# A change to a kernel

A Trainium2 kernel in raw Bass for eight cores. Each change is traced through the code before it is run; then its result is given, and at the end why.

## The inputs

From the reference program:

~~~python
kernel_name = 'mk_adaln_d1_jaxref_2048_7e5292'
~~~

The reference program's inputs, by name, type and shape, before any split over the cores:

~~~text
L0_attn_x: float32 [8, 2048, 2048]
L0_attn_Wq: float32 [2048, 2048]
L0_attn_Wk: float32 [2048, 512]
L0_attn_Wv: float32 [2048, 512]
L0_attn_Wo: float32 [2048, 2048]
L0_ffn_gate_w: float32 [2048, 6144]
L0_ffn_up_w: float32 [2048, 6144]
L0_ffn_down_w: float32 [6144, 2048]
L0_ffn_gate_scale: float32 [6144]
L0_ffn_up_scale: float32 [6144]
L0_ffn_down_scale: float32 [2048]
L0_c: float32 [8, 2048]
L0_wmod: float32 [2048, 12288]
~~~

## The kernel

This version passes the check below. Parts that the changes do not touch are left out, as marked.

~~~python
import math
from contextlib import ExitStack
import numpy as np
import concourse.bass as bass
import concourse.mybir as mybir
from concourse.bass_utils import run_bass_kernel_spmd
F32 = mybir.dt.float32
BF16 = mybir.dt.bfloat16
F8 = mybir.dt.float8e4
AF = mybir.ActivationFunctionType
ALU = mybir.AluOpType
AX = mybir.AxisListType
D = 2048
T = 2048
NK = 16
H, HK, HD = 16, 4, 128
I = 6144
NM = 48
EPS = 1e-5
QSCALE = 1.0 / math.sqrt(HD)
BIG = 1e30
SA, CA, GA_, SB, CB, GB_ = range(6)
_CACHE = {}
MODS = [(v, s) for s in range(4) for v in (SB, CB)]
MOD_STEP = [0, 1, 2, 3, 4, 5, 7, 8]
WB_SEQ = [["wv"] + [("m",) + MODS[i] for i in range(6)] + ["wq2"]
          + [("m", GA_, s) for s in range(4)],
          ["wk", "wq1"] + [("m",) + MODS[i] for i in (6, 7)] + ["wq3"]]
def attention_plan():
    plan = [[] for _ in range(262)]
    def put(tiles, first, slots):
        n = 16 * len(tiles)
        for i in range(n):
            sl = plan[first + i * slots // n]
            tile, kc = tiles[i // 16], i % 16
            if sl and sl[-1][0] == tile:
                sl[-1][2] = kc + 1
            else:
                sl.append([tile, kc, kc + 1])
    for j in range(15):
        tiles = [("q", j + 1, r) for r in range(4)]
        if j in MOD_STEP:
            tiles.append(("m",) + MODS[MOD_STEP.index(j)])
        if j == 12:
            tiles.insert(2, ("m", GA_, 0))
        if j == 13:
            tiles.insert(1, ("m", GA_, 1))
        if j == 14:
            tiles.insert(0, ("m", GA_, 2))
        put(tiles, 16 * j, 16)
    put([("m", GA_, 3)] + [("wo", t) for t in range(4)], 240, 20)
    return plan
PLAN = attention_plan()
HEAD = ([("k", tt, kh) for tt in range(2) for kh in range(4)]
        + [("v", tc) for tc in range(8, 16)]
        + [("k", tt, kh) for tt in range(2, 4) for kh in range(4)])
SA_BEHIND = {("k", 0, 3): 0, ("k", 1, 1): 1, ("k", 1, 3): 2, ("v", 9): 3,
             ("v", 11): 4, ("v", 14): 5, ("k", 2, 1): 6, ("k", 3, 1): 7}
def dense_order():
    order = [("m", CA, s) for s in range(4)]
    order += [("v", tc) for tc in range(8)]
    for tile in HEAD:
        order.append(tile)
        if tile in SA_BEHIND:
            order.append(("sa", SA_BEHIND[tile]))
    order += [("b", 0), ("b", 1)]
    order += [("q", 0, r) for r in range(4)]
    for sl in PLAN:
        order += [tile for tile, lo, hi in sl if hi == 16]
    order += [("wo", t) for t in range(4, 64)]
    return order
ORDER = dense_order()
IDX = {key: i for i, key in enumerate(ORDER)}
# ... lines 74 to 77 left out
FF_ACC = {52 + 10 * s + i: (s, i) for s in range(4) for i in range(4)}
FF_MOD = {56: 0, 66: 1, 76: 2, 86: 3}
DN_LAG = [6 * tc // 8 for tc in range(8)]
NSL = 262
def pos(b):
    return (b + 2) % 4
def key_blocks(qc):
    return min(qc + 1, 5)
def build():
    nc = bass.Bass("TRN2", target_bir_lowering=False)
    stack = ExitStack()
    def dram(name, shape, dtype, kind):
        return nc.dram_tensor(name, shape, dtype, kind=kind).ap()
    xin = dram("x", [T, D], F32, "ExternalInput")
    wq = dram("wq", [D, H * HD], F32, "ExternalInput")
# ... lines 93 to 107 left out
    BASE, LIMIT = 16640, 229344
    def sb(name, shape, dtype, off):
        size = int(np.prod(shape[1:])) * mybir.dt.size(dtype)
        assert off % 32 == 0 and off + size <= LIMIT, (name, off, size)
        return nc.alloc_sbuf_tensor_at(name, shape, dtype, offset=off)
    O_S = BASE
    id_bf = sb("id_bf", [128, 128], BF16, O_S)
# ... lines 115 to 117 left out
    csil = sb("csil", [128, 16], F32, O_S + 1600)
    gsus = sb("gsus", [128, 96], F32, O_S + 1664)
    modc = sb("modc", [128, 4, 16], F32, O_S + 2048)
    bn = sb("bn", [128, 2, 24], F32, O_S + 2304)
    mv = sb("mv", [128, 32, 2], F32, O_S + 2496)
    vare = sb("vare", [128, 32], F32, O_S + 2752)
    sd = sb("sd", [128, 32], F32, O_S + 2880)
    rstd = sb("rstd", [128, 32], F32, O_S + 3008)
    negmax = sb("negmax", [128, 2], F32, O_S + 3136)
    esum = sb("esum", [128, 2], F32, O_S + 3168)
    rsum = sb("rsum", [128, 2], F32, O_S + 3200)
    junk = sb("junk", [128, 2, 128], F32, O_S + 3232)
    bias = sb("bias", [128, 2, 4], F32, O_S + 4256)
    O_C = O_S + 4608
    csib = sb("csib", [128, 16, 128], BF16, O_C)
    wot = sb("wot", [128, 2, 512], F32, O_C)
    gacc = sb("gacc", [128, 512], F32, O_C)
    ones = sb("ones", [128, 128], F32, O_C + 2048)
    O_H = O_C + 4096
# ... lines 137 to 139 left out
    O_A = O_H + 65536
    at = sb("at", [128, 4, 16, 512], BF16, O_A)
    O_K = O_A + 65536
    k_fm = [sb("k_fm%d" % g, [128, T], BF16, off) for g, off in
            enumerate((O_A + 45056, O_A + 61440, O_K + 4096, O_K + 12288))]
# ... lines 145 to 152 left out
    O_B = O_K + 16384
    wb = sb("wb", [128, 2, 16, 512], BF16, O_B)
# ... lines 155 to 157 left out
    O_Q = O_B + 32768
    q_fm = sb("q_fm", [128, 2, 4, 512], BF16, O_Q)
    s_p = sb("s_p", [128, 3, 640], BF16, O_Q + 8192)
    s_pt = sb("s_pt", [128, 2, 5, 4, 128], BF16, O_Q + 12032)
    h2st = sb("h2st", [128, 3, 512], BF16, O_Q + 16384)
    sy = sb("sy", [128, 2, 512], BF16, O_Q + 19456)
    h2b = [sb("h2b0", [128, 16, 512], BF16, O_B),
           sb("h2b1", [128, 16, 512], BF16, O_Q)]
    wa = [sb("wa%d" % i, [128, 16, 512], BF16, off) for i, off in
          enumerate((O_Q, O_H + 49152, O_H + 32768, O_K))]
    sah = sb("sah", [128, 2, 16, 256], BF16, O_Q)
    xs = [sb("xs%d" % i, [128, D], F32, O_A + 16384 * i + 4096) for i in range(2)]
    wq0 = [sb("wq0%d" % i, [128, 8, 512], BF16, O_A + 16384 * i + 4096)
           for i in range(2)]
    xh_at = [O_A + 16384 * (2 + i // 3) + 4096 * (i % 3) for i in range(6)]
    xh_at += [O_A, O_A + 16384]
    xh1 = [sb("xh1%d" % i, [128, D], BF16, xh_at[i]) for i in range(8)]
    sarep = sb("sarep", [128, 16, 128], BF16, O_A + 32768 + 4096)
    xh2 = [sb("xh2%d" % b, [128, 4, D], BF16, off) for b, off in
           enumerate((O_Q, O_A + 32768, O_A + 49152, O_A))]
    d8 = [sb("d8%d" % i, [128, 8, 512], F8, O_B + 16384 + 4096 * i)
          for i in range(4)]
    d8.append(sb("d84", [128, 8, 512], F8, O_C))
    d8 += [sb("d8%d" % i, [128, 8, 512], F8, O_A + 49152 + 4096 * (i - 5))
           for i in range(5, 8)]
    PSf = nc.alloc_psum_tensor("PSf", [128, 4096], F32)
    def bank(i, w=512):
        return PSf[:, 512 * i:512 * i + w]
    def sem(name):
        return stack.enter_context(nc.semaphore(name))
    d_c = sem("d_c")
    d_k = sem("d_k")
    d_m = sem("d_m")
    d_x = [sem("d_x%d" % i) for i in range(2)]
    d_wa = [sem("d_wa%d" % i) for i in range(4)]
    d_sah = [sem("d_sah%d" % i) for i in range(2)]
    d_wq0 = sem("d_wq0")
    d_wb = [sem("d_wb%d" % i) for i in range(2)]
    d_wo = [sem("d_wo%d" % i) for i in range(4)]
    d_ws = sem("d_ws")
# ... lines 198 to 203 left out
    d_h2 = [sem("d_h2%d" % i) for i in range(2)]
    d_yx = [sem("d_yx%d" % i) for i in range(2)]
    d_y = [sem("d_y%d" % i) for i in range(2)]
    c_sil = sem("c_sil")
    c_rep = sem("c_rep")
    dv = sem("dv")
    ln_var = sem("ln_var")
    ln_sd = sem("ln_sd")
    ln_rs = sem("ln_rs")
    ln_xh = sem("ln_xh")
    ln_mm = sem("ln_mm")
    ln_ea = sem("ln_ea")
    ln_ed = sem("ln_ed")
    l2_mm = sem("l2_mm")
    l2_ev = sem("l2_ev")
    mod_c = sem("mod_c")
    sa_rep = sem("sa_rep")
    bias_c = sem("bias_c")
    hs_d = sem("hs_d")
    kb_d = sem("kb_d")
    kb_p = sem("kb_p")
    dt_mm = sem("dt_mm")
    dt_fr = [sem("dt_fr%d" % i) for i in range(2)]
    at_qk = sem("at_qk")
# ... lines 228 to 246 left out
    dn_ev = sem("dn_ev")
    dn_y = sem("dn_y")
    def slab(w, c0, n=512):
        return w[:, c0:c0 + n].rearrange("(c p) n -> p c n", p=128)
    def done(*tile):
        return IDX[tile] + 1
    def landed(*what):
        key = what[0] if len(what) == 1 else what
        for slot in range(2):
            if key in WB_SEQ[slot]:
                return slot, 16 * (WB_SEQ[slot].index(key) + 1)
    def x1_landed(e):
        e.wait_ge(d_x1[0], 96)
        e.wait_ge(d_x1[1], 80)
        e.wait_ge(d_x1[2], 80)
    def sync_program(e):
        e.dma_start(cvec[:, :], c_p).then_inc(d_c, 16)
        e.dma_start(gsus[:, :], gu_p).then_inc(d_c, 16)
        for n in range(16):
            if n >= 2:
                e.wait_ge(ln_xh, n - 1)
            e.dma_start(xs[n % 2][:, :],
                        xin[n * 128:(n + 1) * 128, :]).then_inc(d_x[n % 2], 16)
        def load_x(tc):
            e.dma_start(x1c[tc % 3][:, :], xin[tc * 128:(tc + 1) * 128, :]
                        ).then_inc(d_xr[tc % 3], 16)
        def store_h2(i):
            e.wait_ge(l2_ev, i + 1)
            i -= 32
            e.dma_start(h2s[:, i // 16, i % 16, :],
                        h2st[:, i % 3, :]).then_inc(d_hs[i % 3], 16)
        e.wait_ge(dt_mm, done("q", 15, 3))
        load_x(0)
        load_x(1)
        e.wait_ge(at_av, 64)
        load_x(2)
        for w in range(64):
            tc = w // 4
            if w % 4 == 3:
# ... lines 286 to 288 left out
                if 1 <= tc and tc + 2 < 16:
                    e.wait_ge(d_x1[(tc - 1) % 3], 16 * ((tc - 1) // 3 + 1))
                    e.wait_ge(ln_xh, 16 + tc)
                    load_x(tc + 2)
            if w in LN2_WO:
# ... lines 294 to 298 left out
        x1_landed(e)
        e.wait_ge(ln_xh, 32)
        for s in range(4):
            e.dma_start(ds_b[:, s, :], ds_p[:, s * 512:(s + 1) * 512]
# ... lines 303 to 311 left out
            def load_yx(t):
                g = 32 * f + t
                s, tok = t // 8, f * 1024 + t % 8 * 128
                if g >= 2:
                    e.wait_ge(dn_y, g - 1)
                e.dma_start(yx[:, g % 2, :],
                            x1s[tok:tok + 128, s * 512:(s + 1) * 512]
                            ).then_inc(d_yx[g % 2], 16)
# ... lines 320 to 331 left out
    def gpsimd_program(e):
        e.dma_start(id_bf[:, :], ident).then_inc(d_k, 16)
        e.dma_start(s_mask[:, :, :], mask).then_inc(d_m, 16)
        def load_ca(s):
            e.dma_start(wa[s][:, :, :], slab(wmod, CA * D + s * 512)
                        ).then_inc(d_wa[s], 16)
        def load_sa(i):
            if i < 2:
                e.wait_ge(dt_mm, done("m", CA, 0))
            else:
                e.wait_ge(dt_mm, done("sa", i - 2))
            e.dma_start(sah[:, i % 2, :, :], slab(wmod, SA * D + i * 256, 256)
                        ).then_inc(d_sah[i % 2], 16)
        def load_wb(slot, w, c0):
            e.dma_start(wb[:, slot, :, :], slab(w, c0)).then_inc(d_wb[slot], 16)
        def load_mod(v, s):
            load_wb(landed("m", v, s)[0], wmod, v * D + s * 512)
# ... lines 349 to 352 left out
        for i in range(5):
            load_sa(i)
        e.wait_ge(ln_xh, 16)
        for i in range(2):
            e.dma_start(wq0[i][:, :, :], wq[1024 * i:1024 * (i + 1), 0:512]
                        .rearrange("(c p) n -> p c n", p=128)).then_inc(d_wq0, 16)
        for i in range(5, 8):
            load_sa(i)
        e.wait_ge(bias_c, 2)
        load_mod(*MODS[0])
        load_wb(1, wq, 512)
        for g in range(1, 4):
            e.tensor_scalar(k_fm[g][:, :], k_fm[g][:, :], bias[:, 1, g:g + 1], None,
                            ALU.add).then_inc(kb_p, 1)
        for i in range(1, 3):
            e.wait_ge(dt_mm, done("m", *MODS[i - 1]))
            load_mod(*MODS[i])
        for i in range(3, 6):
            e.wait_ge(dt_mm, done("m", *MODS[i - 1]))
            load_mod(*MODS[i])
        e.wait_ge(dt_mm, done("m", *MODS[5]))
        load_wb(0, wq, 1024)
        e.wait_ge(dt_mm, done("q", 7, 3))
        load_mod(*MODS[6])
        e.wait_ge(dt_mm, done("m", *MODS[6]))
        load_mod(*MODS[7])
        e.wait_ge(dt_mm, done("m", *MODS[7]))
        load_wb(1, wq, 1536)
        for s in range(4):
            if s == 0:
                e.wait_ge(dt_mm, done("q", 11, 3))
            else:
                e.wait_ge(dt_mm, done("m", GA_, s - 1))
            load_mod(GA_, s)
            e.wait_ge(dt_mm, done("q", 12 + s, 3))
            e.dma_start(wos[:, s, :, :], slab(wo, s * 512)).then_inc(d_wo[s], 16)
        def load_gu(n):
            p = n % 12
            e.dma_start(gu8[:, n % 2, 0, :, :], slab(gw, p * 512)).then_inc(
                d_gu[n % 2], 16)
            e.dma_start(gu8[:, n % 2, 1, :, :], slab(uw, p * 512)).then_inc(
                d_gu[n % 2], 16)
        def load_d8(n):
            s, pc = n % 24 // 6, n % 6
            o = n - 8
            if o >= 0:
                if o % 6 == 5:
                    e.wait_ge(dn_mm, 8 * (o // 6 + 1))
                else:
                    e.wait_ge(dn_pc, 5 * (o // 6) + o % 6 + 1)
            e.dma_start(d8[n % 8][:, :, :],
                        dw[pc * 1024:(pc + 1) * 1024, s * 512:(s + 1) * 512]
                        .rearrange("(c p) n -> p c n", p=128)).then_inc(
                            d_d8[n % 8], 16)
        def load_gb(s):
            e.dma_start(ws[:, :, :], slab(wmod, GB_ * D + s * 512)).then_inc(d_ws, 16)
# ... lines 409 to 438 left out
    def tensor_program(e):
        def four(dst, chunks, dc):
            for c in range(4):
                mm = e.transpose(dst.bitcast(BF16)[:, c * 128:(c + 1) * 128],
                                 chunks[c][:, dc * 128:(dc + 1) * 128], id_bf[:, :])
            return mm
        def ln1_tile(L):
            b, dc = LN1[L]
            if dc == 0:
                e.wait_ge(ln_xh, 4 * (b + 1))
            if L >= 4:
                e.wait_ge(ln_ea if L % 2 == 0 else ln_ed, L // 2 - 1)
            k = b % 2 * 4
            four(bank(L % 4), xh1[k:k + 4], dc).then_inc(ln_mm, 1)
        def ln2_tile(i, base):
            b, dc = i // 16, i % 16
            if dc == 0:
                e.wait_ge(ln_xh, 20 + 4 * b)
            if i >= 4:
                e.wait_ge(l2_ev, i - 3)
            four(bank(base + i % 4), [xh2[b][:, c, :] for c in range(4)], dc
                 ).then_inc(l2_mm, 1)
        def dense(tile, lo=0, hi=16):
            t = IDX[tile]
            out = bank(6 + t % 2)
            if lo == 0 and t >= 2:
                e.wait_ge(dt_fr[t % 2], t // 2)
            if tile[0] == "m" and tile[1] == CA:
                s = tile[2]
                e.wait_ge(d_wa[s], 16)
                for kc in range(16):
                    mm = e.matmul(out, csib[:, kc, :], wa[s][:, kc, :],
                                  start=(kc == 0), stop=(kc == 15))
            elif tile[0] == "m":
                slot, count = landed(*tile)
                if lo == 0:
                    e.wait_ge(d_wb[slot], count)
                for kc in range(lo, hi):
                    mm = e.matmul(out, csib[:, kc, :], wb[:, slot, kc, :],
                                  start=(kc == 0), stop=(kc == 15))
            elif tile[0] == "sa":
                i = tile[1]
                e.wait_ge(d_sah[i % 2], 16 * (i // 2 + 1))
                for kc in range(16):
                    mm = e.matmul(bank(6 + t % 2, 256), csib[:, kc, :],
                                  sah[:, i % 2, kc, :],
                                  start=(kc == 0), stop=(kc == 15))
            elif tile[0] == "b":
                for kc in range(16):
                    mm = e.matmul(out, sarep[:, kc, :], wb[:, tile[1], kc, :],
                                  start=(kc == 0), stop=(kc == 15))
            elif tile[0] == "v":
                tc = tile[1]
                if tc == 0:
                    e.wait_ge(d_wb[0], 16)
                if tc % 4 == 0:
                    e.wait_ge(ln_ea, 8 * (tc // 4 + 1))
# ... lines 496 to 501 left out
            elif tile[0] == "k":
                tt, kh = tile[1:]
                if tile == ("k", 0, 0):
                    e.wait_ge(d_wb[1], 16)
                for kc in range(16):
                    mm = e.matmul(out, wb[:, 1, kc, kh * 128:(kh + 1) * 128],
                                  h[:, tt, kc, :],
                                  start=(kc == 0), stop=(kc == 15))
            elif tile[0] == "q":
                j, r = tile[1:]
                g, tt = j // 4, j % 4
                if lo == 0 and r == 0:
                    if j == 0:
                        e.wait_ge(d_wq0, 32)
                    if g == 0:
                        e.wait_ge(hs_d, 16 * (tt + 1))
                    elif tt == 0:
                        slot, count = landed("wq%d" % g)
                        e.wait_ge(d_wb[slot], count)
                for kc in range(lo, hi):
                    w = wq0[kc // 8][:, kc % 8, :] if g == 0 else wb[:, g % 2, kc, :]
# ... lines 523 to 532 left out
                                          tc % 4 * 128:(tc % 4 + 1) * 128],
                                  wos[:, s, kc, :],
                                  start=(kc == 0), stop=(kc == 15))
            if hi == 16:
                mm.then_inc(dt_mm, 1)
        e.wait_ge(d_k, 16)
        e.wait_ge(c_rep, 1)
        dense(("m", CA, 0))
        for s in range(1, 4):
            dense(("m", CA, s))
            for L in range(8 if s == 1 else 4):
                ln1_tile(L if s == 1 else 4 * s + L)
        for tc in range(8):
            dense(("v", tc))
            if tc < 4:
                for L in range(16 + 4 * tc, 20 + 4 * tc):
                    ln1_tile(L)
        for tile in HEAD:
            dense(tile)
            if tile in SA_BEHIND:
                dense(("sa", SA_BEHIND[tile]))
            if tile[:2] == ("k", 1):
                for L in range(32 + 4 * tile[2], 36 + 4 * tile[2]):
                    ln1_tile(L)
            if tile[0] == "v" and tile[1] < 12:
                for L in range(16 + 4 * tile[1], 20 + 4 * tile[1]):
                    ln1_tile(L)
        e.wait_ge(sa_rep, 1)
        for i in range(2):
            dense(("b", i))
        for r in range(4):
            dense(("q", 0, r))
        for m in range(NSL):
            todo = PLAN[m]
            if m < 256:
                j, r = m // 16, m % 4
                g, qc = j // 4, m // 4 % 16
                if m % 16 < 4:
                    q = IDX["q", j, r]
                    e.wait_ge(dt_fr[q % 2], q // 2 + 1)
                if m == 0:
                    e.wait_ge(kb_d, 1)
                    e.wait_ge(d_m, 16)
                    e.wait_ge(ln_ea, 32)
# ... lines 577 to 634 left out
        for f in range(2):
# ... lines 636 to 675 left out
            for rnd in range(24 + DN_LAG[7]):
                for tc in range(8):
# ... lines 678 to 696 left out
                    if pc == 5:
                        mm.then_inc(dn_mm, 1)
                    elif tc == 7:
                        mm.then_inc(dn_pc, 1)
    def vector_program(e):
        own = [0]
        def mark(ins):
            own[0] += 1
            ins.then_inc(dv, 1)
        def settle():
            e.wait_ge(dv, own[0])
        def spread(n):
            settle()
            mark(e.bn_aggr(mv[:, n, :], bn[:, n % 2, :]))
            settle()
            e.tensor_scalar(vare[:, n:n + 1], mv[:, n, 1:2], EPS, None,
                            ALU.add).then_inc(ln_var, 1)
        def stats(n, tile):
            for i in range(4):
                mark(e.bn_stats(bn[:, n % 2, 6 * i:6 * i + 6],
                                tile[:, 512 * i:512 * (i + 1)]))
            spread(n)
        def inverse(n):
            e.wait_ge(ln_sd, n + 1)
            mark(e.reciprocal(rstd[:, n:n + 1], sd[:, n:n + 1]))
            settle()
        def ln1_chunk(n):
            if n < 16:
                e.wait_ge(d_x[n % 2], 16 * (n // 2 + 1))
                stats(n, xs[n % 2])
        def ln1_normal(n):
            inverse(n)
            if n in (8, 12):
                e.wait_ge(ln_mm, 16 if n == 8 else 32)
            e.tensor_scalar(xh1[n % 8][:, :], xs[n % 2][:, :], mv[:, n, 0:1],
                            rstd[:, n:n + 1], ALU.subtract,
                            ALU.mult).then_inc(ln_xh, 1)
        def ln1_evict(L):
            b, dc = LN1[L]
            e.wait_ge(ln_mm, L + 1)
            e.tensor_scalar(h[:, b, dc, :], bank(L % 4).bitcast(BF16)[:, 0:512],
                            modc[:, 1, dc:dc + 1], None, ALU.mult
                            ).then_inc(ln_ed, 1)
        def diagonals(t, dst, n):
            e.wait_ge(dt_mm, t + 1)
            eye = id_bf[:, :].unsqueeze(1).broadcast_to([128, 2, 128])
            for i in range(n // 2):
                settle()
                mark(e.tensor_tensor(
                    junk[:, :, :], bank(6 + t % 2)[:, i * 256:(i + 1) * 256]
                    .rearrange("p (a b) -> p a b", a=2), eye, ALU.mult))
                settle()
                ins = e.tensor_reduce(dst[:, 2 * i:2 * i + 2], junk[:, :, :], AX.X,
                                      ALU.add)
                if i < n // 2 - 1:
                    mark(ins)
            ins.then_inc(dt_fr[t % 2], 1)
            e.wait_ge(dt_fr[t % 2], t // 2 + 1)
        def mod_columns(t, v, s):
            row = {SA: 0, CA: 1, SB: 2, CB: 3}[v]
            dst = modc[:, row, 4 * s:4 * s + 4]
            diagonals(t, dst, 4)
            if v in (CA, CB):
                e.tensor_scalar(dst, dst, 1.0, None, ALU.add).then_inc(mod_c, 1)
        def replicate(dst, src, sig):
            for kc in range(16):
                ins = e.tensor_scalar(dst[:, kc, :], id_bf[:, :], 0.0,
                                      src[:, kc:kc + 1], ALU.mult, ALU.add)
            ins.then_inc(sig, 1)
        e.wait_ge(c_sil, 1)
        e.wait_ge(d_c, 32)
        e.wait_ge(d_k, 16)
        replicate(csib, csil, c_rep)
        ln1_chunk(0)
        for n in range(4):
            ln1_chunk(n + 1)
            ln1_normal(n)
        for s in range(2):
            mod_columns(IDX["m", CA, s], CA, s)
        e.wait_ge(mod_c, 2)
        for L in range(1, 8, 2):
            ln1_evict(L)
        for n in range(4, 8):
            ln1_chunk(n + 1)
            ln1_normal(n)
        for s in range(2, 4):
            mod_columns(IDX["m", CA, s], CA, s)
            e.wait_ge(mod_c, 1 + s)
            for L in range(4 * s + 1, 4 * s + 4, 2):
                ln1_evict(L)
        for L in range(17, 32, 2):
            ln1_evict(L)
        for n in range(8, 16):
            ln1_chunk(n + 1)
            ln1_normal(n)
        def sa_columns(i):
            diagonals(IDX["sa", i], modc[:, 0, 2 * i:2 * i + 2], 2)
        for tile in HEAD:
            if tile in SA_BEHIND:
                sa_columns(SA_BEHIND[tile])
            if tile[:2] == ("k", 1):
                for L in range(33 + 4 * tile[2], 36 + 4 * tile[2], 2):
                    ln1_evict(L)
            if tile[0] == "v" and tile[1] < 12:
                for L in range(17 + 4 * tile[1], 20 + 4 * tile[1], 2):
                    ln1_evict(L)
        replicate(sarep, modc[:, 0, :], sa_rep)
        def shift(b, dc):
            e.tensor_scalar(h[:, b, dc, :], h[:, b, dc, :], modc[:, 0, dc:dc + 1],
                            None, ALU.add).then_inc(hs_d, 1)
        for dc in range(16):
            shift(0, dc)
        for i in range(2):
            diagonals(IDX["b", i], bias[:, i, :], 4)
            e.sem_inc(bias_c, 1)
        e.tensor_scalar(k_fm[0][:, :], k_fm[0][:, :], bias[:, 1, 0:1], None,
                        ALU.add).then_inc(kb_d, 1)
        def q_evict(j, r):
            t = IDX["q", j, r]
            e.wait_ge(dt_mm, t + 1)
            e.tensor_scalar(q_fm[:, j % 2, r, :], bank(6 + t % 2), -QSCALE, None,
                            ALU.mult).then_inc(dt_fr[t % 2], 1)
        def gate_row(dst, src, sg):
            settle()
            mark(e.tensor_scalar(sg, src, 0.0, 2.0, ALU.is_ge, ALU.mult))
            settle()
            return e.scalar_tensor_tensor(dst, sg, 1.0, src, ALU.subtract, ALU.mult)
        def ga_evict(t, s):
            e.wait_ge(dt_mm, t + 1)
            dst = ga_b[:, s * 512:(s + 1) * 512]
            for half in range(2):
                part = dst[:, 256 * half:256 * (half + 1)]
                src = bank(6 + t % 2)[:, 256 * half:256 * (half + 1)]
                sg = junk[:, :, :].rearrange("p a b -> p (a b)")
                ins = gate_row(part, src, sg)
                if half == 0:
                    mark(ins)
                    settle()
                else:
                    ins.then_inc(dt_fr[t % 2], 1)
                    e.wait_ge(dt_fr[t % 2], t // 2 + 1)
                mark(e.tensor_scalar(part, part, 0.25, None, ALU.max))
                settle()
                ins = e.scalar_tensor_tensor(part, sg, 1.0, part, ALU.subtract,
                                             ALU.mult)
                if half == 0:
                    mark(ins)
                else:
                    ins.then_inc(ga_ok, 1)
        def wo_evict(w):
            tc, s = w // 4, w % 4
            t = IDX["wo", w]
            x1 = x1c[tc % 3][:, s * 512:(s + 1) * 512]
            if w < 4:
                e.wait_ge(ga_ok, s + 1)
            e.wait_ge(dt_mm, t + 1)
            e.tensor_tensor(wot[:, w % 2, :], bank(6 + t % 2),
                            ga_b[:, s * 512:(s + 1) * 512],
                            ALU.mult).then_inc(dt_fr[t % 2], 1)
            e.wait_ge(dt_fr[t % 2], t // 2 + 1)
            if s == 0:
                e.wait_ge(d_xr[tc % 3], 16 * (tc // 3 + 1))
            e.tensor_tensor(x1, wot[:, w % 2, :], x1, ALU.add).then_inc(wo_x1, 1)
            e.wait_ge(wo_x1, w + 1)
            mark(e.bn_stats(bn[:, tc % 2, 6 * s:6 * s + 6], x1))
            if s == 3:
                spread(16 + tc)
        def ln2_scale(n):
            inverse(n)
            e.tensor_scalar(nmr[:, n:n + 1], mv[:, n, 0:1], rstd[:, n:n + 1], -1.0,
                            ALU.mult, ALU.mult).then_inc(ln_rs, 1)
        for r in range(4):
            for dc in range(4 * r, 4 * r + 4):
                shift(1, dc)
            q_evict(0, r)
        for m in range(NSL):
            if m < 32:
                shift(2 + m // 16, m % 16)
# ... lines 875 to 880 left out
            if 1 <= m < 257:
# ... lines 882 to 887 left out
                e.tensor_scalar(s_p[:, it % 3, 0:w], s_p[:, it % 3, 0:w],
                                rsum[:, it % 2:it % 2 + 1], None,
                                ALU.mult).then_inc(at_nm, 1)
            if m >= 7 and (m - 7) % 4 == 0 and m - 7 < 256:
                k = (m - 7) // 4
                g, qc = k // 16, k % 16
                e.wait_ge(at_av, k + 1)
                e.tensor_scalar(
                    at[:, pos(qc // 4), 4 * g:4 * g + 4,
                       qc % 4 * 128:(qc % 4 + 1) * 128],
                    bank(5).rearrange("p (a b) -> p a b", a=4),
                    bias[:, 0, g:g + 1], None, ALU.add).then_inc(at_ae, 1)
            for tile, lo, hi in PLAN[m]:
                if hi < 16:
                    continue
                if tile[0] == "q":
                    q_evict(*tile[1:])
                elif tile[0] == "wo":
                    wo_evict(tile[1])
                elif tile[1] == GA_:
                    ga_evict(IDX[tile], tile[2])
                else:
                    mod_columns(IDX[tile], *tile[1:])
        for w in range(4, 64):
            wo_evict(w)
            if w % 4 == 0:
                ln2_scale(15 + w // 4)
        ln2_scale(31)
        e.memset(ones[:, :], 1.0).then_inc(one_ok, 1)
        for f in range(2):
            for u in range(96):
# ... lines 919 to 922 left out
                e.scalar_tensor_tensor(
                    fuse[:, m, tt * 512:(tt + 1) * 512], bank(g % 2 * 2 + 1),
                    gsus[:, 48 + m:49 + m], sy[:, g % 2, :],
                    ALU.mult, ALU.mult).then_inc(gu_fu, 1)
                if f == 0 and u in FF_ACC:
                    s, i = FF_ACC[u]
# ... lines 929 to 932 left out
                    for kc in range(4 * i, 4 * i + 4):
# ... lines 934 to 941 left out
                        else:
                            e.scalar_tensor_tensor(
                                gacc[:, :], ws[:, kc, :], csil[:, kc:kc + 1],
                                gacc[:, :], ALU.mult, ALU.add).then_inc(gb_ac, 1)
                if f == 0 and u in FF_MOD:
                    s = FF_MOD[u]
# ... lines 948 to 971 left out
    def scalar_program(e):
        def root(n):
            e.wait_ge(ln_var, n + 1)
            e.sqrt(sd[:, n:n + 1], vare[:, n:n + 1]).then_inc(ln_sd, 1)
        def ln1_evict(L):
            b, dc = LN1[L]
            e.wait_ge(ln_mm, L + 1)
            e.activation(h[:, b, dc, :], bank(L % 4).bitcast(BF16)[:, 0:512],
                         AF.Identity, bias=0.0,
                         scale=modc[:, 1, dc:dc + 1]).then_inc(ln_ea, 1)
        def ln2_normal(n):
            e.wait_ge(ln_rs, n - 15)
            e.activation(xh2[n // 4 - 4][:, n % 4, :], x1c[(n - 16) % 3][:, :],
                         AF.Identity, bias=nmr[:, n:n + 1],
                         scale=rstd[:, n:n + 1]).then_inc(ln_xh, 1)
        def ln2_evict(i, base):
            b, dc = i // 16, i % 16
# ... lines 989 to 996 left out
            e.activation(dst, bank(base + i % 4).bitcast(BF16)[:, 0:512],
                         AF.Identity, bias=modc[:, 2, dc:dc + 1],
                         scale=modc[:, 3, dc:dc + 1]).then_inc(l2_ev, 1)
        def v_evict(tc):
            t = IDX["v", tc]
            e.wait_ge(dt_mm, t + 1)
            for i in range(2):
                ins = e.copy(v_two[i][:, :, tc * 128:(tc + 1) * 128],
                             bank(6 + t % 2)[:, i * 256:(i + 1) * 256]
                             .rearrange("p (a b) -> p a b", a=2))
            ins.then_inc(dt_fr[t % 2], 1)
        def k_evict(tt, kh):
            t = IDX["k", tt, kh]
            e.wait_ge(dt_mm, t + 1)
            e.copy(k_fm[kh][:, tt * 512:(tt + 1) * 512],
                   bank(6 + t % 2)).then_inc(dt_fr[t % 2], 1)
        e.wait_ge(d_c, 32)
        e.activation(csil[:, :], cvec[:, :], AF.Silu, bias=0.0,
                     scale=1.0).then_inc(c_sil, 1)
        for n in range(4):
            root(n)
        e.wait_ge(mod_c, 2)
        for L in range(0, 8, 2):
            ln1_evict(L)
        for n in range(4, 8):
            root(n)
        for s in range(2, 4):
            e.wait_ge(mod_c, 1 + s)
            for L in range(4 * s, 4 * s + 4, 2):
                ln1_evict(L)
        for tc in range(8):
            v_evict(tc)
            if tc < 4:
                ln1_evict(16 + 4 * tc)
                ln1_evict(18 + 4 * tc)
            if tc % 2 == 0:
                root(8 + tc // 2)
        for tile in HEAD:
            if tile[0] == "v":
                v_evict(tile[1])
                if tile[1] < 12:
                    ln1_evict(16 + 4 * tile[1])
                    ln1_evict(18 + 4 * tile[1])
                continue
            k_evict(*tile[1:])
            if tile[1] == 0:
                root(12 + tile[2])
            if tile[1] == 1:
                ln1_evict(32 + 4 * tile[2])
                ln1_evict(34 + 4 * tile[2])
        for m in range(258):
            if m >= 2:
                it = m - 2
                quad = it // 4
                nb = key_blocks(quad % 16)
                e.wait_ge(at_tr, it + 1)
# ... lines 1053 to 1097 left out
def _host_consts():
    i = np.arange(128)[:, None]
    j = np.arange(128)[None, :]
    mask = np.zeros((128, 2, 128), np.float32)
    mask[:, 0, :] = np.where(j > i, 0.0, BIG)
    mask[:, 1, :] = np.where(j <= i, 0.0, BIG)
    return mask, np.eye(128, dtype=np.float32)
# ... lines 1105 to 1137 left out
~~~

## The check

Each version is built for the chip and then run in the instruction-level simulator with its race detector on. The run must end, and the outputs must be finite and agree with the reference within bounds. A version can fail by a data race, a semaphore race, a deadlock, NaN or inf, wrong values, a read of memory that it has not written, or a refusal by the build. The simulator fills memory that was never written with NaN and refuses most reads of bytes that still belong to an earlier tile. The race detector takes semaphore waits and drains, with what follows from them, as order. Queue order serves between TensorE's matmuls and transposes, except in the row-tile case below; on another engine it does not order a compute instruction's write after an earlier compute instruction's read, whatever the distance. It also counts as data races, when nothing orders them, two engines on one PSUM bank and 32-partition quadrant, reads included; two matmuls from different row tiles of one tiling mode into one bank and quadrant; and two Pool instructions in which different Q7 cores both read or both write the same 16 partitions, the cores being counted from each operand's start partition. A wait on an engine's compute instruction covers its earlier compute instructions. Most reads of SBUF or PSUM bytes last written under another tensor's name are refused, padding included.

## Change 1, to the kernel above

~~~diff
--- before.py
+++ after.py
@@ -51,20 +51,17 @@
     put([("m", GA_, 3)] + [("wo", t) for t in range(4)], 240, 20)
     return plan
 PLAN = attention_plan()
-HEAD = ([("k", tt, kh) for tt in range(2) for kh in range(4)]
-        + [("v", tc) for tc in range(8, 16)]
-        + [("k", tt, kh) for tt in range(2, 4) for kh in range(4)])
-SA_BEHIND = {("k", 0, 3): 0, ("k", 1, 1): 1, ("k", 1, 3): 2, ("v", 9): 3,
-             ("v", 11): 4, ("v", 14): 5, ("k", 2, 1): 6, ("k", 3, 1): 7}
+HEAD = [t for b in range(4) for t in [("v", 4 * b + i) for i in range(4)]
+        + [("k", b, kh) for kh in range(4)]]
+SA_BEHIND = {("v", 9): 0, ("v", 11): 1, ("k", 2, 1): 2, ("k", 2, 3): 3,
+             ("v", 13): 4, ("v", 15): 5, ("k", 3, 0): 6, ("k", 3, 1): 7}
 def dense_order():
     order = [("m", CA, s) for s in range(4)]
-    order += [("v", tc) for tc in range(8)]
     for tile in HEAD:
         order.append(tile)
         if tile in SA_BEHIND:
             order.append(("sa", SA_BEHIND[tile]))
-    order += [("b", 0), ("b", 1)]
-    order += [("q", 0, r) for r in range(4)]
+    order += [("b", 1), ("b", 0)] + [("q", 0, r) for r in range(4)]
     for sl in PLAN:
         order += [tile for tile, lo, hi in sl if hi == 16]
     order += [("wo", t) for t in range(4, 64)]
@@ -127,6 +124,8 @@
     esum = sb("esum", [128, 2], F32, O_S + 3168)
     rsum = sb("rsum", [128, 2], F32, O_S + 3200)
     junk = sb("junk", [128, 2, 128], F32, O_S + 3232)
+    csilb = sb("csilb", [128, 16], BF16, O_S + 4288)
+    sab = sb("sab", [128, 16], BF16, O_S + 4320)
     bias = sb("bias", [128, 2, 4], F32, O_S + 4256)
     O_C = O_S + 4608
     csib = sb("csib", [128, 16, 128], BF16, O_C)
@@ -164,15 +163,15 @@
     h2b = [sb("h2b0", [128, 16, 512], BF16, O_B),
            sb("h2b1", [128, 16, 512], BF16, O_Q)]
     wa = [sb("wa%d" % i, [128, 16, 512], BF16, off) for i, off in
-          enumerate((O_Q, O_H + 49152, O_H + 32768, O_K))]
+          enumerate((O_Q, O_H + 16384, O_H + 32768, O_K))]
     sah = sb("sah", [128, 2, 16, 256], BF16, O_Q)
-    xs = [sb("xs%d" % i, [128, D], F32, O_A + 16384 * i + 4096) for i in range(2)]
+    xs = [sb("xs%d" % i, [128, D], F32, off) for i, off in
+          enumerate((O_A + 4096, O_A + 20480, O_H + 49152, O_H + 57344))]
     wq0 = [sb("wq0%d" % i, [128, 8, 512], BF16, O_A + 16384 * i + 4096)
            for i in range(2)]
     xh_at = [O_A + 16384 * (2 + i // 3) + 4096 * (i % 3) for i in range(6)]
     xh_at += [O_A, O_A + 16384]
     xh1 = [sb("xh1%d" % i, [128, D], BF16, xh_at[i]) for i in range(8)]
-    sarep = sb("sarep", [128, 16, 128], BF16, O_A + 32768 + 4096)
     xh2 = [sb("xh2%d" % b, [128, 4, D], BF16, off) for b, off in
            enumerate((O_Q, O_A + 32768, O_A + 49152, O_A))]
     d8 = [sb("d8%d" % i, [128, 8, 512], F8, O_B + 16384 + 4096 * i)
@@ -188,7 +187,7 @@
     d_c = sem("d_c")
     d_k = sem("d_k")
     d_m = sem("d_m")
-    d_x = [sem("d_x%d" % i) for i in range(2)]
+    d_x = [sem("d_x%d" % i) for i in range(4)]
     d_wa = [sem("d_wa%d" % i) for i in range(4)]
     d_sah = [sem("d_sah%d" % i) for i in range(2)]
     d_wq0 = sem("d_wq0")
@@ -207,6 +206,7 @@
     c_sil = sem("c_sil")
     c_rep = sem("c_rep")
     dv = sem("dv")
+    c_bf = sem("c_bf")
     ln_var = sem("ln_var")
     ln_sd = sem("ln_sd")
     ln_rs = sem("ln_rs")
@@ -216,9 +216,7 @@
     ln_ed = sem("ln_ed")
     l2_mm = sem("l2_mm")
     l2_ev = sem("l2_ev")
-    mod_c = sem("mod_c")
-    sa_rep = sem("sa_rep")
-    bias_c = sem("bias_c")
+    sa_bf = sem("sa_bf")
     hs_d = sem("hs_d")
     kb_d = sem("kb_d")
     kb_p = sem("kb_p")
@@ -250,6 +248,9 @@
         return w[:, c0:c0 + n].rearrange("(c p) n -> p c n", p=128)
     def done(*tile):
         return IDX[tile] + 1
+    def freed(e, *tile):
+        t = IDX[tile]
+        e.wait_ge(dt_fr[t % 2], t // 2 + 1)
     def landed(*what):
         key = what[0] if len(what) == 1 else what
         for slot in range(2):
@@ -263,10 +264,14 @@
         e.dma_start(cvec[:, :], c_p).then_inc(d_c, 16)
         e.dma_start(gsus[:, :], gu_p).then_inc(d_c, 16)
         for n in range(16):
-            if n >= 2:
-                e.wait_ge(ln_xh, n - 1)
-            e.dma_start(xs[n % 2][:, :],
-                        xin[n * 128:(n + 1) * 128, :]).then_inc(d_x[n % 2], 16)
+            if n == 4:
+                e.wait_ge(d_wa[3], 16)
+            if n == 6:
+                e.wait_ge(d_wb[0], 16)
+            if n >= 4:
+                e.wait_ge(ln_xh, n - 3)
+            e.dma_start(xs[n % 4][:, :],
+                        xin[n * 128:(n + 1) * 128, :]).then_inc(d_x[n % 4], 16)
         def load_x(tc):
             e.dma_start(x1c[tc % 3][:, :], xin[tc * 128:(tc + 1) * 128, :]
                         ).then_inc(d_xr[tc % 3], 16)
@@ -358,9 +363,11 @@
                         .rearrange("(c p) n -> p c n", p=128)).then_inc(d_wq0, 16)
         for i in range(5, 8):
             load_sa(i)
-        e.wait_ge(bias_c, 2)
+        e.wait_ge(dt_mm, done("b", 1))
+        load_wb(1, wq, 512)
+        e.wait_ge(dt_mm, done("b", 0))
         load_mod(*MODS[0])
-        load_wb(1, wq, 512)
+        freed(e, "b", 1)
         for g in range(1, 4):
             e.tensor_scalar(k_fm[g][:, :], k_fm[g][:, :], bias[:, 1, g:g + 1], None,
                             ALU.add).then_inc(kb_p, 1)
@@ -458,6 +465,12 @@
                 e.wait_ge(l2_ev, i - 3)
             four(bank(base + i % 4), [xh2[b][:, c, :] for c in range(4)], dc
                  ).then_inc(l2_mm, 1)
+        def columns(out, w, vec, n, lo=0, hi=16):
+            for i in range(lo * n, hi * n):
+                j, kc = i // 16, i % 16
+                mm = e.matmul(out[:, j:j + 1], w[:, kc, j * 128:(j + 1) * 128],
+                              vec[:, kc:kc + 1], start=(kc == 0), stop=(kc == 15))
+            return mm
         def dense(tile, lo=0, hi=16):
             t = IDX[tile]
             out = bank(6 + t % 2)
@@ -466,12 +479,16 @@
             if tile[0] == "m" and tile[1] == CA:
                 s = tile[2]
                 e.wait_ge(d_wa[s], 16)
-                for kc in range(16):
-                    mm = e.matmul(out, csib[:, kc, :], wa[s][:, kc, :],
-                                  start=(kc == 0), stop=(kc == 15))
+                mm = columns(out, wa[s], csilb, 4)
+            elif tile[0] == "m" and tile[1] != GA_:
+                slot, count = landed(*tile)
+                if lo == 0:
+                    e.wait_ge(d_wb[slot], count)
+                mm = columns(out, wb[:, slot], csilb, 4, lo, hi)
             elif tile[0] == "m":
                 slot, count = landed(*tile)
                 if lo == 0:
+                    e.wait_ge(c_rep, 1)
                     e.wait_ge(d_wb[slot], count)
                 for kc in range(lo, hi):
                     mm = e.matmul(out, csib[:, kc, :], wb[:, slot, kc, :],
@@ -479,14 +496,9 @@
             elif tile[0] == "sa":
                 i = tile[1]
                 e.wait_ge(d_sah[i % 2], 16 * (i // 2 + 1))
-                for kc in range(16):
-                    mm = e.matmul(bank(6 + t % 2, 256), csib[:, kc, :],
-                                  sah[:, i % 2, kc, :],
-                                  start=(kc == 0), stop=(kc == 15))
+                mm = columns(out, sah[:, i % 2], csilb, 2)
             elif tile[0] == "b":
-                for kc in range(16):
-                    mm = e.matmul(out, sarep[:, kc, :], wb[:, tile[1], kc, :],
-                                  start=(kc == 0), stop=(kc == 15))
+                mm = columns(out, wb[:, tile[1]], sab, 4)
             elif tile[0] == "v":
                 tc = tile[1]
                 if tc == 0:
@@ -536,29 +548,20 @@
             if hi == 16:
                 mm.then_inc(dt_mm, 1)
         e.wait_ge(d_k, 16)
-        e.wait_ge(c_rep, 1)
-        dense(("m", CA, 0))
-        for s in range(1, 4):
+        e.wait_ge(c_bf, 1)
+        for s in range(4):
             dense(("m", CA, s))
-            for L in range(8 if s == 1 else 4):
-                ln1_tile(L if s == 1 else 4 * s + L)
-        for tc in range(8):
-            dense(("v", tc))
-            if tc < 4:
-                for L in range(16 + 4 * tc, 20 + 4 * tc):
-                    ln1_tile(L)
+            for L in range(4 * s, 4 * s + 4):
+                ln1_tile(L)
         for tile in HEAD:
             dense(tile)
             if tile in SA_BEHIND:
                 dense(("sa", SA_BEHIND[tile]))
-            if tile[:2] == ("k", 1):
-                for L in range(32 + 4 * tile[2], 36 + 4 * tile[2]):
-                    ln1_tile(L)
-            if tile[0] == "v" and tile[1] < 12:
-                for L in range(16 + 4 * tile[1], 20 + 4 * tile[1]):
-                    ln1_tile(L)
-        e.wait_ge(sa_rep, 1)
-        for i in range(2):
+            if tile[0] == "k" and tile[1] < 3 and tile[2] >= 2:
+                for L in range(8 * tile[2] - 16, 8 * tile[2] - 8):
+                    ln1_tile(16 * (tile[1] + 1) + L)
+        e.wait_ge(sa_bf, 1)
+        for i in (1, 0):
             dense(("b", i))
         for r in range(4):
             dense(("q", 0, r))
@@ -721,14 +724,13 @@
             mark(e.reciprocal(rstd[:, n:n + 1], sd[:, n:n + 1]))
             settle()
         def ln1_chunk(n):
-            if n < 16:
-                e.wait_ge(d_x[n % 2], 16 * (n // 2 + 1))
-                stats(n, xs[n % 2])
+            e.wait_ge(d_x[n % 4], 16 * (n // 4 + 1))
+            stats(n, xs[n % 4])
         def ln1_normal(n):
             inverse(n)
             if n in (8, 12):
                 e.wait_ge(ln_mm, 16 if n == 8 else 32)
-            e.tensor_scalar(xh1[n % 8][:, :], xs[n % 2][:, :], mv[:, n, 0:1],
+            e.tensor_scalar(xh1[n % 8][:, :], xs[n % 4][:, :], mv[:, n, 0:1],
                             rstd[:, n:n + 1], ALU.subtract,
                             ALU.mult).then_inc(ln_xh, 1)
         def ln1_evict(L):
@@ -737,27 +739,15 @@
             e.tensor_scalar(h[:, b, dc, :], bank(L % 4).bitcast(BF16)[:, 0:512],
                             modc[:, 1, dc:dc + 1], None, ALU.mult
                             ).then_inc(ln_ed, 1)
-        def diagonals(t, dst, n):
+        def column_evict(tile, dst, plus=0.0):
+            t = IDX[tile]
             e.wait_ge(dt_mm, t + 1)
-            eye = id_bf[:, :].unsqueeze(1).broadcast_to([128, 2, 128])
-            for i in range(n // 2):
-                settle()
-                mark(e.tensor_tensor(
-                    junk[:, :, :], bank(6 + t % 2)[:, i * 256:(i + 1) * 256]
-                    .rearrange("p (a b) -> p a b", a=2), eye, ALU.mult))
-                settle()
-                ins = e.tensor_reduce(dst[:, 2 * i:2 * i + 2], junk[:, :, :], AX.X,
-                                      ALU.add)
-                if i < n // 2 - 1:
-                    mark(ins)
-            ins.then_inc(dt_fr[t % 2], 1)
-            e.wait_ge(dt_fr[t % 2], t // 2 + 1)
-        def mod_columns(t, v, s):
+            e.tensor_scalar(dst, bank(6 + t % 2, dst.shape[1]), plus, None,
+                            ALU.add).then_inc(dt_fr[t % 2], 1)
+        def mod_columns(v, s):
             row = {SA: 0, CA: 1, SB: 2, CB: 3}[v]
-            dst = modc[:, row, 4 * s:4 * s + 4]
-            diagonals(t, dst, 4)
-            if v in (CA, CB):
-                e.tensor_scalar(dst, dst, 1.0, None, ALU.add).then_inc(mod_c, 1)
+            column_evict(("m", v, s), modc[:, row, 4 * s:4 * s + 4],
+                         1.0 if v in (CA, CB) else 0.0)
         def replicate(dst, src, sig):
             for kc in range(16):
                 ins = e.tensor_scalar(dst[:, kc, :], id_bf[:, :], 0.0,
@@ -765,52 +755,40 @@
             ins.then_inc(sig, 1)
         e.wait_ge(c_sil, 1)
         e.wait_ge(d_c, 32)
+        e.tensor_scalar(csilb[:, :], csil[:, :], 0.0, None, ALU.add).then_inc(c_bf, 1)
+        def ln1_block(b):
+            ln1_chunk(4 * b)
+            for n in range(4 * b, 4 * b + 4):
+                if n % 4 < 3:
+                    ln1_chunk(n + 1)
+                ln1_normal(n)
+        ln1_block(0)
         e.wait_ge(d_k, 16)
         replicate(csib, csil, c_rep)
-        ln1_chunk(0)
-        for n in range(4):
-            ln1_chunk(n + 1)
-            ln1_normal(n)
-        for s in range(2):
-            mod_columns(IDX["m", CA, s], CA, s)
-        e.wait_ge(mod_c, 2)
-        for L in range(1, 8, 2):
-            ln1_evict(L)
-        for n in range(4, 8):
-            ln1_chunk(n + 1)
-            ln1_normal(n)
-        for s in range(2, 4):
-            mod_columns(IDX["m", CA, s], CA, s)
-            e.wait_ge(mod_c, 1 + s)
+        for s in range(4):
+            mod_columns(CA, s)
+            freed(e, "m", CA, s)
             for L in range(4 * s + 1, 4 * s + 4, 2):
                 ln1_evict(L)
-        for L in range(17, 32, 2):
-            ln1_evict(L)
-        for n in range(8, 16):
-            ln1_chunk(n + 1)
-            ln1_normal(n)
-        def sa_columns(i):
-            diagonals(IDX["sa", i], modc[:, 0, 2 * i:2 * i + 2], 2)
+        ln1_block(1)
         for tile in HEAD:
+            if tile[0] == "k" and tile[1] < 3 and tile[2] >= 2:
+                b, kh = tile[1:]
+                for L in range(8 * kh - 15, 8 * kh - 8, 2):
+                    ln1_evict(16 * (b + 1) + L)
+                if kh == 3 and b < 2:
+                    ln1_block(b + 2)
             if tile in SA_BEHIND:
-                sa_columns(SA_BEHIND[tile])
-            if tile[:2] == ("k", 1):
-                for L in range(33 + 4 * tile[2], 36 + 4 * tile[2], 2):
-                    ln1_evict(L)
-            if tile[0] == "v" and tile[1] < 12:
-                for L in range(17 + 4 * tile[1], 20 + 4 * tile[1], 2):
-                    ln1_evict(L)
-        replicate(sarep, modc[:, 0, :], sa_rep)
+                i = SA_BEHIND[tile]
+                column_evict(("sa", i), modc[:, 0, 2 * i:2 * i + 2])
+        freed(e, "sa", 6)
+        freed(e, "sa", 7)
+        e.tensor_scalar(sab[:, :], modc[:, 0, :], 0.0, None, ALU.add).then_inc(sa_bf, 1)
         def shift(b, dc):
             e.tensor_scalar(h[:, b, dc, :], h[:, b, dc, :], modc[:, 0, dc:dc + 1],
                             None, ALU.add).then_inc(hs_d, 1)
         for dc in range(16):
             shift(0, dc)
-        for i in range(2):
-            diagonals(IDX["b", i], bias[:, i, :], 4)
-            e.sem_inc(bias_c, 1)
-        e.tensor_scalar(k_fm[0][:, :], k_fm[0][:, :], bias[:, 1, 0:1], None,
-                        ALU.add).then_inc(kb_d, 1)
         def q_evict(j, r):
             t = IDX["q", j, r]
             e.wait_ge(dt_mm, t + 1)
@@ -865,6 +843,12 @@
             inverse(n)
             e.tensor_scalar(nmr[:, n:n + 1], mv[:, n, 0:1], rstd[:, n:n + 1], -1.0,
                             ALU.mult, ALU.mult).then_inc(ln_rs, 1)
+        for i in (1, 0):
+            column_evict(("b", i), bias[:, i, :])
+        freed(e, "b", 0)
+        freed(e, "b", 1)
+        e.tensor_scalar(k_fm[0][:, :], k_fm[0][:, :], bias[:, 1, 0:1], None,
+                        ALU.add).then_inc(kb_d, 1)
         for r in range(4):
             for dc in range(4 * r, 4 * r + 4):
                 shift(1, dc)
@@ -907,7 +891,7 @@
                 elif tile[1] == GA_:
                     ga_evict(IDX[tile], tile[2])
                 else:
-                    mod_columns(IDX[tile], *tile[1:])
+                    mod_columns(*tile[1:])
         for w in range(4, 64):
             wo_evict(w)
             if w % 4 == 0:
@@ -1015,35 +999,22 @@
                      scale=1.0).then_inc(c_sil, 1)
         for n in range(4):
             root(n)
-        e.wait_ge(mod_c, 2)
-        for L in range(0, 8, 2):
-            ln1_evict(L)
-        for n in range(4, 8):
-            root(n)
-        for s in range(2, 4):
-            e.wait_ge(mod_c, 1 + s)
+        for s in range(4):
+            freed(e, "m", CA, s)
             for L in range(4 * s, 4 * s + 4, 2):
                 ln1_evict(L)
-        for tc in range(8):
-            v_evict(tc)
-            if tc < 4:
-                ln1_evict(16 + 4 * tc)
-                ln1_evict(18 + 4 * tc)
-            if tc % 2 == 0:
-                root(8 + tc // 2)
         for tile in HEAD:
             if tile[0] == "v":
                 v_evict(tile[1])
-                if tile[1] < 12:
-                    ln1_evict(16 + 4 * tile[1])
-                    ln1_evict(18 + 4 * tile[1])
                 continue
-            k_evict(*tile[1:])
-            if tile[1] == 0:
-                root(12 + tile[2])
-            if tile[1] == 1:
-                ln1_evict(32 + 4 * tile[2])
-                ln1_evict(34 + 4 * tile[2])
+            tt, kh = tile[1:]
+            k_evict(tt, kh)
+            if tt < 3 and kh < 2:
+                for n in range(4 * tt + 4 + 2 * kh, 4 * tt + 6 + 2 * kh):
+                    root(n)
+            elif tt < 3:
+                for L in range(8 * kh - 16, 8 * kh - 8, 2):
+                    ln1_evict(16 * (tt + 1) + L)
         for m in range(258):
             if m >= 2:
                 it = m - 2
~~~

### Trace

1. Diff inventory, in order.
- `HEAD`, `SA_BEHIND`, `dense_order`: v and k tiles interleaved per block, sa tiles re-placed, ("b", 1) ahead of ("b", 0).
- `csilb`, `sab`: new 32-byte SBUF tensors. `wa[1]` moves to O_H + 16384, `xs` gets four buffers, `sarep` goes.
- Semaphores: four `d_x`, new `c_bf`, `sa_bf`; `mod_c`, `sa_rep`, `bias_c` removed. `freed` helper on `dt_fr`.
- sync: x loads four deep, with waits on `d_wa[3]` and `d_wb[0]`.
- gpsimd: wq slab after ("b", 1), mod slab after ("b", 0), `freed` before the k_fm additions.
- tensor: `columns` N = 1 matmuls in banks 6/7; LN1 tiles moved behind ("k", b, 2) and ("k", b, 3).
- vector: `column_evict`, `ln1_block`, new HEAD loop, bias eviction in the order 1, 0.
- scalar: roots at ("k", tt, 0..1), LN1 evictions at ("k", tt, 2..3).

2. Small tensors. `junk` ends at O_S + 3232 + 1024 = 4256, `bias` takes 4256 to 4288, `csilb` 4288 to 4320, `sab` 4320 to 4352, and O_C is O_S + 4608. No overlap, and every offset is a multiple of 32. Vector writes `csilb` after `c_sil`, and PE waits `c_bf` before reading it. `sab` is written after `freed(e, "sa", 6)` and `freed(e, "sa", 7)`, which cover the last sa evictions of both parities.

3. Does `wa[1]` or `xs` collide with h? xs[2] and xs[3] fill O_H + 49152 to O_H + 65536, where wa[1] used to be. The declaration of h is among the left-out lines; its indexing `h[:, b, dc, :]` and the 65536 bytes up to O_A suggest 16384 bytes per block, which puts them in block 3. Block 3 is evicted after `ln_mm`, whose first tile waits `ln_xh` 16, so all x reads are over. wa[1] sits in block 1; its first eviction waits `ln_mm` 17, an LN1 transpose issued after the CA matmuls, and the PE completes in program order. Both orderings hold.

4. x loads. For n = 4 the sync waits `ln_xh` 1, so chunk 0 has been normalised; n = 15 waits 12, so chunk 11 has. Vector waits `d_x[n % 4]` at 16 * (n // 4 + 1), and two loads of one slot never fly together. The `d_wa[3]` load lies partly in left-out gpsimd lines; nothing printed makes it depend on chunk 4.

5. `columns`. i // 16 is the output column, so each column's 16 matmuls run consecutively. A start flag on column j clears the written bits of the bank but not the data of earlier columns, as the Trainium skill's PSUM page states, so columns 0 to j-1 keep finished sums. A PLAN split at lo/hi resumes inside a column with no other tile in that bank, since `put` lays tiles out one after another. The result lands channel-on-partition, which is what modc holds. Operands are bf16 in SBUF with fp32 PSUM output, all legal.

6. Is `dt_fr` still well ordered with evictions split between Vector and Scalar? Tile t starts after `dt_fr[t % 2]` reaches t // 2, so the eviction of t follows that of t - 2. Each count has one possible producer, and `freed` cannot be met by another.

7. First LN1 block. Vector runs `ln1_block(0)`, needing roots 0..3, which Scalar issues unconditionally. PE does CA 0, L 0..3, CA 1, L 4..7; L = 4 waits `ln_ea` 1, given by Scalar after `freed` CA 0. CA 2 (t = 2) waits `dt_fr[0]` 1. Everything advances through s = 3.

8. Block 1 and block 2 production. Vector's `ln1_block(1)` needs roots 4..7. Scalar issues them after `k_evict(0, 0)` and `k_evict(0, 1)`; the PE work up to there, v 0..3 and k (0, 0..1), needs only block 0 and Scalar evictions. Vector then evicts block 1 at k (0, 2..3) and runs `ln1_block(2)`, needing roots 8..11 from Scalar at k (1, 0..1). The tiles between are v 4..7 and k, all Scalar-evicted. No Vector action outside `ln1_block(2)` is needed meanwhile, so this trip completes.

9. Block 3 is the same pattern, but with sa tiles in between. Indices in ORDER: CA 0..3, v 0..3 = 4..7, k (0, ·) = 8..11, v 4..7 = 12..15, k (1, ·) = 16..19, v 8 = 20, v 9 = 21, sa 0 = 22, v 10 = 23, v 11 = 24, sa 1 = 25, k (2, 0) = 26.
Who frees sa 0? Vector, through `column_evict(("sa", i), ...)` when its HEAD loop reaches ("v", 9). Before that, at ("k", 1, 3), it runs `if kh == 3 and b < 2: ln1_block(b + 2)`, which is `ln1_block(3)` with n = 12..15. `ln1_normal(12)` calls `inverse`, which waits `ln_sd` 13.

10. Who raises `ln_sd` to 13? Scalar's root(12). The roots issued earlier are 0..3, 4..7 at tt = 0 and 8..11 at tt = 1, twelve in all. root(12) comes from `range(4 * tt + 4 + 2 * kh, ...)` with tt = 2, kh = 0, after `k_evict(2, 0)`. In program order that follows `v_evict(11)`, which waits `dt_mm` 25.
PE reaches v 11 with t = 24 and executes `e.wait_ge(dt_fr[t % 2], t // 2)`, that is `dt_fr[0]` >= 12. The even tiles below 24 are 0, 2, ..., 22, exactly twelve, and the last is sa 0. Its eviction stands behind `ln1_block(3)` on Vector.

11. Is there another way round the ring? PE issues in order and stops at v 11; Scalar stops at `v_evict(11)`; Vector stops at `ln_sd` 13. No other engine increments `ln_sd` in printed code, and `dt_fr[0]` increments come only from evictions. The sa 0 load itself is free: it waits only CA 0. The cycle holds on every timing: Vector waits for Scalar, Scalar for PE, PE for Vector.

12. Remaining places. sa loads 5..7 after `ln_xh` 16 would depend on the stuck block as well. Bias evictions come after the shifts of block 0 and before `kb_d`; `freed(e, "b", 1)` on gpsimd covers its bias read. The GA tiles gained `c_rep`, so `csib` is written before use.

13. Weighing. Layout, columns and counts close on printed lines. The one fault is the three-engine cycle around sa 0, v 11 and root(12), reached on every schedule before any output. The forecast is a hang.

Verdict before the run: it deadlocks (chance of passing: 3 in 100).

### Result

The version deadlocked.

~~~text
DeadlockException: Deadlock detected!
simulate(): machine quiescent with 5 timeline(s) still parked — deadlock:
  Core 0: ACT waits for PE, PE waits for ACT.
  Core 0: ACT is stuck at I-22571 (EventSemaphore, just before kernel.py:988): dt_mm (Sem164) is 24 and must be >= 25. PE I-1701 (Matmult, kernel.py:510) would add 1, but comes 16 instructions after I-1685, where PE is stuck; 161 more instructions would add to it.
  Core 0: PE is stuck at I-1685 (EventSemaphore, just before kernel.py:510): dt_fr0 (Sem165) is 11 and must be >= 12. ACT I-22573 (TensorCopy, kernel.py:988) would add 1, but comes 2 instructions after I-22571, where ACT is stuck; 81 more instructions would add to it.
  Core 0: DVE is stuck at I-18759 (EventSemaphore, just before kernel.py:724): ln_sd (Sem152) is 12 and must be >= 13. ACT I-22577 (Activation, kernel.py:959) would add 1, but comes 6 instructions after I-22571, where ACT is stuck; 19 more instructions would add to it.
  Core 0: SP is stuck at I-160 (EventSemaphore, just before kernel.py:276): dt_mm (Sem164) is 24 and must be >= 121. PE I-1701 (Matmult, kernel.py:510) would add 1, but comes 16 instructions after I-1685, where PE is stuck; 161 more instructions would add to it.
  Core 0: PL is stuck at I-587 (EventSemaphore, just before kernel.py:348): dt_mm (Sem164) is 24 and must be >= 26. PE I-1701 (Matmult, kernel.py:510) would add 1, but comes 16 instructions after I-1685, where PE is stuck; 161 more instructions would add to it.
~~~

## Trying a fix

Steps 9 to 11 found it: dt_fr0 at 11 lacks the count of sa 0, dt_mm at 24 lacks v 11, and ln_sd at 12 lacks root(12). DVE must evict sa 0 and sa 1 before ln1_block(3); moving that call leaves ACT untouched.

~~~diff
--- before.py
+++ after.py
@@ -777,9 +777,11 @@
                 for L in range(8 * kh - 15, 8 * kh - 8, 2):
                     ln1_evict(16 * (b + 1) + L)
-                if kh == 3 and b < 2:
-                    ln1_block(b + 2)
+                if kh == 3 and b == 0:
+                    ln1_block(2)
             if tile in SA_BEHIND:
                 i = SA_BEHIND[tile]
                 column_evict(("sa", i), modc[:, 0, 2 * i:2 * i + 2])
+            if tile == ("v", 11):
+                ln1_block(3)
         freed(e, "sa", 6)
         freed(e, "sa", 7)
~~~

With sa 0 and sa 1 evicted first, PE can run v 11, k (2, 0) and k (2, 1), so ACT reaches root(12) to root(15) while DVE runs ln1_block(3). The sa 2 eviction follows it and is first needed by k (2, 3). Each root follows its variance. The remaining risk is a race or wrong value in later code that the deadlock hid, chiefly in left-out lines; the printed waits close. Chance of passing: 84 in 100.

The patched version passed the check.

The patched version passed, not run on a chip: the patch cures the ring with all intended parts kept. `ln1_block(3)` now starts only after sa 1 is evicted.

"DVE must evict sa 0 and sa 1 before ln1_block(3)" is too strong: by the printed waits, Scalar could instead issue roots 12 to 15 after its evictions at `("k", 1, 3)`. For the chosen place both evictions are needed, since k (2, 1) is t = 27 and needs sa 1's bank.

## Why change 1 failed

The deciding rule comes from the code: each engine's program order plus its semaphore waits. Before the change Scalar issued roots 12 to 15 at `("k", 0, kh)`, the last of them behind `("k", 0, 3)` and ahead of sa 0, and Vector normalised chunks 8 to 15 before its HEAD loop. No LN1 root stood behind an sa tile's bank. The message's two-engine ring names Scalar's copy in `v_evict(11)` as the next count for PE's wait, but that copy evicts the tile that PE has yet to compute; the missing twelfth count is Vector's eviction of sa 0, behind the `ln_sd` wait that the message lists for DVE. A chip executing the failing version's waits would hang too (not run).

The trace in hindsight. The forecast was right. Steps 9 and 10 decided it, and step 11 closed the ring.

Step 2, "both parities", is false: sa 6 is index 39 and sa 7 is 41, both odd. The even sa 0, 2 and 4 are covered because the wait on Vector's sa 7 eviction covers its earlier instructions.

Step 7, "unconditionally", is false: `root` waits `ln_var` >= n + 1.

Step 8, "needs only block 0 and Scalar evictions", is false: v 0 (t = 4) waits `dt_fr[0]` >= 2, met by Vector's evictions of CA 0 and CA 2, which precede `ln1_block(1)`.

Step 3 rests on the left-out declaration of h, so step 13's "close on printed lines" is too strong for the layout. The deadlock does not settle that overlap, but the patched version keeps the same `wa` and `xs` placement and passed. Step 4 rests partly on left-out gpsimd lines, and the message bears it out: SP is stuck at `dt_mm` >= 121, the wait after all sixteen x loads, so its waits on `d_wa[3]` and `d_wb[0]` were met.

To carry over. When tiles are reordered across in-order engines, list for each blocking wait the producer's position in its own program, and check that none sits behind a tile whose bank is freed only after that wait.
